# A change to a kernel

A Trainium2 kernel in Tile for eight cores. Each change is traced through the code before it is run; then its result is given, and at the end why.

## The inputs

From the reference program:

~~~python
kernel_name = 'mk_seq_postln_d1_jaxref_r4_d93ed7'
~~~

The reference program's inputs, by name, type and shape, before any split over the cores:

~~~text
L0_attn_x: bfloat16 [2, 2048, 256]
L0_attn_w_dw: bfloat16 [256, 3]
L0_attn_w_pw: bfloat16 [256, 256]
L0_attn_w_qkv: bfloat16 [768, 256]
L0_attn_w_o: bfloat16 [256, 256]
L0_attn_w_gate: bfloat16 [256, 256]
L0_attn_b_gate: bfloat16 [256]
L0_attn_ln_g: bfloat16 [256]
L0_attn_ln_b: bfloat16 [256]
L0_attn_w_moe_gate: bfloat16 [4, 256]
L0_attn_w1: bfloat16 [4, 1024, 256]
L0_attn_b1: bfloat16 [4, 1024]
L0_attn_w2: bfloat16 [4, 256, 1024]
L0_attn_b2: bfloat16 [4, 256]
L0_ffn_W_router: bfloat16 [256, 8]
L0_ffn_b_router: bfloat16 [8]
L0_ffn_W1: bfloat16 [8, 256, 1024]
L0_ffn_b1: bfloat16 [8, 1024]
L0_ffn_W2: bfloat16 [8, 1024, 256]
L0_ffn_b2: bfloat16 [8, 256]
~~~

## The kernel

This version passes the check below. Parts that the changes do not touch are left out, as marked.

~~~python
import numpy as np
import ml_dtypes
import concourse.bass as bass
from concourse import mybir
from concourse.libnrt import PhysicalAddress, logical_to_physical_core_id
from concourse.kernels.custom_comms.operand import get_peer_info
BF = mybir.dt.bfloat16
F32 = mybir.dt.float32
I32 = mybir.dt.int32
U32 = mybir.dt.uint32
ACT = mybir.ActivationFunctionType
ALU = mybir.AluOpType
AX = mybir.AxisListType
ENGT = mybir.EngineType
NOSYNC = mybir.DependencyInfo(mybir.DependencyClass.NoSync, mybir.DependencyReason.DATA)
ALL8 = [list(range(8))]
NPBF = ml_dtypes.bfloat16
T = 512
NB = 4
D = 256
HB = 2
HT = 256
def input_shard_spec():
    return {
        "L0_attn_w1": (("core_a", "core_b"), "hbm", None),
        "L0_attn_w2": (("core_a", "core_b"), None, "hbm"),
    }
def _tables():
    inv = 1.0 / 10000.0 ** (np.arange(0, 16, 2, dtype=np.float64) / 16)
    pos = np.arange(2048, dtype=np.float64)
    th = pos[None, :] * inv[:, None]
    d = np.arange(128)
    i = (d % 16) // 2
# ... lines 34 to 42 left out
    bd = bd.reshape(128, 136)
    causal = (np.arange(128)[:, None] <= np.arange(128)[None, :]).astype(np.float32)
    ident = np.eye(128)
    z = np.zeros((128, 128))
    rot = np.zeros((128, 128))
    for q in range(64):
        rot[2 * q + 1, 2 * q] = -1.0
        rot[2 * q, 2 * q + 1] = 1.0
    id2 = np.concatenate([ident, rot], axis=1)
    con1 = np.concatenate(
        [np.tile(causal, (1, 4)), np.tile((causal - 1) * 1e30, (1, 4)), bd, bd], axis=1
    )
    con2 = np.concatenate(
        [
            z, ident, z,
            np.triu(np.ones((128, 128)), 1),
            np.ones((128, 128)),
            np.arange(1, 257)[None, :].repeat(128, 0),
            np.stack([np.arange(1, 129), np.zeros(128)], 1)[:, None, :].repeat(8, 1).reshape(128, 16),
            np.stack([np.arange(129, 257), np.zeros(128)], 1)[:, None, :].repeat(8, 1).reshape(128, 16),
        ],
        axis=1,
    )
    even = ((d // 16) % 2 == 0).astype(np.float32)
    conf = np.concatenate([ident, np.arange(8)[None, :].repeat(128, 0)], axis=1).astype(np.float32)
    pc = np.zeros((8, 128, 12), np.float32)
    for p in range(8):
        pc[p, :, 0] = 0.0 if p % 4 == 0 else 1.0
        pc[p, :, 1] = 1.0 - pc[p, :, 0]
        pc[p, :, 2] = even
        pc[p, :, 3] = 1 - even
        for r in range(8):
            pc[p, :, 4 + r] = 1.0 if (r // 4 == p // 4 and r < p) else 0.0
    return cs.astype(NPBF), id2.astype(NPBF), con1.astype(NPBF), con2.astype(NPBF), conf, pc
def _peer(arm, q):
    ph = logical_to_physical_core_id(arm.logical - arm.logical % 8 + q, arm.node_id_4)
    return PhysicalAddress.from_phys(ph, node_id=arm.node_id_4)
def _engines(src, dst):
    return bin(get_peer_info(src, dst).peer_dma_mask).count("1")
def kernel(tc, ins, outs):
    from contextlib import ExitStack
    with ExitStack() as es:
        _body(tc, ins, outs, es)
def _body(tc, ins, outs, es):
    nc = tc.nc
    V, S, G, PE = nc.vector, nc.scalar, nc.gpsimd, nc.tensor
# ... lines 89 to 94 left out
    pc_d = nc.inline_tensor(pc_np.reshape(8 * 128, 12), name="pc_tab")
    cp = es.enter_context(tc.sbuf_pool(name="cp", bufs=1))
    wk = es.enter_context(tc.sbuf_pool(name="wk", bufs=2))
    ps = es.enter_context(tc.psum_pool(name="ps", bufs=1))
    def ct(shape, dt, name, tag=None):
        return cp.tile(shape, dt, name=name, tag=tag or name)
    def wt(shape, dt, name, tag=None, bufs=2):
        return wk.tile(shape, dt, name=name, tag=tag or name, bufs=bufs)
    def pmm(shape, dt=F32):
        return ps.tile(shape, dt, name="mm", tag="mm", bufs=3)
    def ptr(shape, dt=BF):
        return ps.tile(shape, dt, name="tr", tag="tr", bufs=3)
    def pacc(shape, dt=F32):
        return ps.tile(shape, dt, name="acc", tag="acc", bufs=1)
    def pfa(shape, dt=F32):
        return ps.tile(shape, dt, name="fa", tag="fa", bufs=1)
    def behind(m, first):
        tc.add_manual_dep(m.ins, first.ins.name, NOSYNC, reason="first write of the bank")
    pid = nc.sync.partition_id()
    x = ins["L0_attn_x"].rearrange("b t d -> (b t) d")
# ... lines 115 to 160 left out
    br_b = ct([128, 8], BF, "br_b")
    nc.sync.dma_start(out=br_b[:], in_=ins["L0_ffn_b_router"].rearrange("(a d) -> a d", a=1).to_broadcast([128, 8]))
    ident = idt[:, 0:128]
    rot = idt[:, 128:256]
    cmask = con1[:, 0:512]
    negm = con1[:, 512:1024]
    bd2 = con1[:, 1024:1296]
    ones_r0 = con1[:, 0:128]
    id0 = con2[:, 0:384]
    tri = con2[:, 384:512]
    ones128 = con2[:, 512:640]
    iota1 = con2[:, 640:896]
    tokc = con2[:, 896:928].rearrange("p (a e two) -> p a e two", a=2, two=2)
    identf = conf[:, 0:128]
# ... lines 175 to 185 left out
    for _ in range(10):
        PE.matmul(wu[:], zbf[:, 0:128], zbf[:], start=True, stop=True)
    wdf = ct([128, 2, 3], F32, "wdf")
    V.tensor_copy(wdf[:], wdw[:])
    wpd = ct([128, 3, 2, D], BF, "wpd")
    tp = ptr([128, 2, 2, 128])
    for k in range(2):
        for b in range(2):
            PE.transpose(tp[:, k, b, :], wpn[:, b, k * 128 : k * 128 + 128], ident)
    for k in range(2):
        for j in range(3):
            src = tp[:, k].rearrange("p b t -> p (b t)")
            if (k * 3 + j) % 2 == 0:
                V.tensor_scalar(wpd[:, j, k, :], src, wdf[:, k, j : j + 1], None, ALU.mult)
            else:
                S.activation(wpd[:, j, k, :], src, ACT.Copy, scale=wdf[:, k, j : j + 1])
    wqT = ct([128, 2, 768], BF, "wqT", "wqT")
    wrT = ct([128, 2, 512], BF, "wrT")
    def qkw(which):
        lo = which * 2
        for mat, dst, eng in ((ident, wqT, V.tensor_copy), (rot, wrT, S.copy)):
            if which == 2 and mat is rot:
                continue
            tp = ptr([128, 2, 2, 128], F32)
            for k in range(2):
                for b in range(2):
                    PE.matmul(tp[:, k, b, :], wqn[:, lo + b, k * 128 : k * 128 + 128], mat, start=True, stop=True)
            eng(dst[:, :, lo * 128 : lo * 128 + 256], tp[:].rearrange("p k b t -> p k (b t)"))
# ... lines 214 to 238 left out
    W8a = ct([128, 8, 1024], BF, "W8a")
    W8b = ct([128, 8, 1024], BF, "W8b")
    def share(i):
        tp = ptr([128, 1024])
        if i == 0:
            for k in range(2):
                for fb in range(4):
                    PE.transpose(tp[:, k * 512 + fb * 128 : k * 512 + fb * 128 + 128], w1s[:, fb, k * 128 : k * 128 + 128], ident)
        else:
            for fb in range(4):
                for k in range(2):
                    PE.transpose(tp[:, fb * 256 + k * 128 : fb * 256 + k * 128 + 128], w2s[:, k, fb * 128 : fb * 128 + 128], ident)
        V.tensor_copy(wsh[:, i, 0:512], tp[:, 0:512])
        S.copy(wsh[:, i, 512:1024], tp[:, 512:1024])
    def share_send(i):
        dst = (W8a, W8b)[i]
        with tc.collective(replica_groups=ALL8, shared_outs=[dst[:]], sems=1) as cc:
            inc = cc.remote_dma_broadcast_einops(dst[:], wsh[:, i, :], remote_sem=cc.sems[0], repeat="R p f -> S p R f")
            cc.wait_inc(cc.sems[0], inc, acquire=[dst[:]])
# ... lines 258 to 291 left out
        p_ = pacc([128, D])
# ... lines 293 to 302 left out
    def state(n):
        p_ = pacc([128, 2, 136])
        for c in range(2):
            for b in range(n):
                PE.matmul(p_[:, c, :], kt[:, b, c * 128 : c * 128 + 128], va[:, b, c * 8 : c * 8 + 8, :].rearrange("p h m -> p (h m)"), start=(b == 0), stop=(b == n - 1))
        return p_
    p_ = state(NB)
# ... lines 310 to 324 left out
        p_ = state(j + 1)
# ... lines 326 to 334 left out
    vc = ct([128, 128], F32, "vc")
# ... lines 336 to 340 left out
    wr = ct([128, 2, 8], F32, "wr")
    V.tensor_copy(wr[:], wr_b[:])
    br = ct([128, 8], F32, "br")
# ... lines 344 to 348 left out
        p_ = pmm([128, D])
# ... lines 350 to 354 left out
    hT = ct([128, 2, T], BF, "hT", "xT")
    gw = ct([128, NB, 4], F32, "gw")
    acc = ct([128, NB, D], F32, "acc")
    gwp = ct([128, NB, 128], BF, "gwp")
    G.memset(gwp[:].rearrange("p b e -> p (b e)"), 0.0)
    def rstd(mv, n):
        rs = wt([128, n], F32, "brs%d" % n)
        V.tensor_scalar(rs[:], mv, 1e-5, None, ALU.add)
        G.tensor_tensor(rs[:], rs[:], nhalf[:, 0:n], ALU.pow)
        return rs
    def stats(mv, src):
        st = wt([128, 6], F32, "bst")
        V.bn_stats(st[:], src)
        V.bn_aggr(mv, st[:])
    A = {}
    def blk(b):
        return slice(b * 128, b * 128 + 128)
# ... lines 372 to 394 left out
    for c in range(2):
        V.tensor_tensor(
            sp[:, c * 136 : c * 136 + 136].rearrange("p (h m) -> p h m", m=17),
            bd2[:, 0:136].rearrange("p (h m) -> p h m", m=17),
            pre[:, c * 17 : c * 17 + 17].unsqueeze(1).to_broadcast([128, 8, 17]),
            ALU.mult,
        )
    w1f = ct([128, 16, 1024], BF, "w1f")
    w2f = ct([128, 64, D], BF, "w2f")
    V.tensor_copy(w1f[0:1, :, 0], W8b[0:1, 7, 0:16])
    V.tensor_copy(w2f[0:1, 0:64:8, 0], W8b[0:1, 6, 0:8])
    for e in range(8):
        nc.sync.dma_start(out=w1f[:, e * 2 : e * 2 + 2, :], in_=ins["L0_ffn_W1"][e].rearrange("(k p) f -> p k f", p=128))
        nc.sync.dma_start(out=w2f[:, e * 8 : e * 8 + 8, :], in_=ins["L0_ffn_W2"][e].rearrange("(b p) d -> p b d", p=128))
    def values(b):
        bs = blk(b)
        sT = A["sT", b]
        av = (pacc if b % 2 == 0 else pfa)([128, 272])
        first = PE.matmul(av[:], ident, zbf[:, 0:272], start=True, stop=False, skip_group_check=True)
        if b > 0:
            for c in range(2):
                PE.matmul(av[:, c * 136 : c * 136 + 136], qT[:, c, bs], sl[:, b - 1, c * 136 : c * 136 + 136], start=False, stop=False, skip_group_check=True)
        for i in range(4):
            for c in range(2):
                for j in range(2):
                    h = c * 8 + i * 2 + j
                    PE.matmul(av[:, h * 17 : h * 17 + 17], sT[:, i, (c * 2 + j) * 128 : (c * 2 + j) * 128 + 128], va[:, b, h, :], start=False, stop=False, skip_group_check=True)
        for c in range(2):
            PE.matmul(av[:, c * 136 : c * 136 + 136], qT[:, c, bs], sp[:, c * 136 : c * 136 + 136], start=False, stop=(c == 1), skip_group_check=True)
        avv = av[:].rearrange("p (h m) -> p h m", m=17)
        rd = wt([128, 16], F32, "rd")
        V.tensor_scalar(rd[:], avv[:, :, 16], 1e-6, None, ALU.add)
        V.reciprocal(rd[:], rd[:])
        at = wt([128, 16, 16], BF, "at")
        V.tensor_tensor(at[:], avv[:, :, 0:16], rd[:].unsqueeze(2).to_broadcast([128, 16, 16]), ALU.mult)
        A["at", b] = at
    def output(b):
        at = A["at", b]
        tp = ptr([128, 2, 128])
        for k in range(2):
            PE.transpose(tp[:, k, :], at[:].rearrange("p h m -> p (h m)")[:, k * 128 : k * 128 + 128], ident)
        aT = wt([128, 2, 128], BF, "aT")
        S.copy(aT[:], tp[:])
        po = pmm([128, 2, D])
        for k in range(2):
            PE.matmul(po[:, 0, :], aT[:, k, :], woT[:, k, :], start=(k == 0), stop=(k == 1), skip_group_check=True)
        for k in range(2):
            PE.matmul(po[:, 1, k * 128 : k * 128 + 128], x1T[:, k, 1 + b * 128 : 129 + b * 128], ident, start=True, stop=True, skip_group_check=True)
        go = wt([128, D], F32, "go", "rpz")
        V.scalar_tensor_tensor(go[:], gate[:, b, :], 1.0, po[:, 0, :], ALU.add, ALU.mult)
        V.tensor_tensor(x2[:, b, :], go[:], po[:, 1, :], ALU.add)
        if b % 2 == 0:
            A["mv", b // 2] = wt([128, 2, 2], F32, "bmv")
        stats(A["mv", b // 2][:, b % 2, :], x2[:, b, :])
    def hidden(hf):
        mv = A["mv", hf]
        rs = rstd(mv[:, :, 1], 2)
        nb = wt([128, 2], F32, "nb")
        V.scalar_tensor_tensor(nb[:], mv[:, :, 0], -1.0, rs[:], ALU.mult, ALU.mult)
        for i in range(2):
            b = hf * HB + i
            bs = blk(b)
            xh = wt([128, D], BF, "xh")
            if i == 0:
                S.activation(xh[:], x2[:, b, :], ACT.Identity, bias=nb[:, i : i + 1], scale=rs[:, i : i + 1])
            else:
                V.tensor_scalar(xh[:], x2[:, b, :], rs[:, i : i + 1], nb[:, i : i + 1], ALU.mult, ALU.add)
            tp = ptr([128, 2, 128])
            for k in range(2):
                PE.transpose(tp[:, k, :], xh[:, k * 128 : k * 128 + 128], ident)
            V.tensor_scalar(hT[:, 0, bs], tp[:, 0, :], vc[:, 112:113], vc[:, 114:115], ALU.mult, ALU.add)
            S.activation(hT[:, 1, bs], tp[:, 1, :], ACT.Identity, bias=vc[:, 115:116], scale=vc[:, 113:114])
    def gating(hf):
        b0 = hf * HB
        bb = slice(b0, b0 + 2)
        lp = ptr([128, 2, 4], F32)
        for i in range(2):
            for k in range(2):
                PE.matmul(lp[:, i, :], hT[:, k, (b0 + i) * 128 : (b0 + i) * 128 + 128], wmg[:, k, :], start=(k == 0), stop=(k == 1))
        mx = wt([128, 2], F32, "mx")
        V.tensor_reduce(mx[:], lp[:], AX.X, ALU.max)
        lg = wt([128, 2, 4], F32, "lg")
        V.tensor_tensor(lg[:], lp[:], mx[:].unsqueeze(2).to_broadcast([128, 2, 4]), ALU.subtract)
        th = wt([128, 2, 4], F32, "th")
        S.activation(th[:], lg[:], ACT.Tanh, scale=0.5)
        de = wt([128, 2, 4], F32, "de")
        V.tensor_scalar(de[:], th[:], -1.0, 1.0, ALU.mult, ALU.add)
        V.reciprocal(de[:], de[:])
        ex = wt([128, 2, 4], F32, "ex")
        V.scalar_tensor_tensor(ex[:], th[:], 1.0, de[:], ALU.add, ALU.mult)
        sm = wt([128, 2], F32, "sm")
        V.tensor_reduce(sm[:], ex[:], AX.X, ALU.add)
        V.reciprocal(sm[:], sm[:])
        V.tensor_tensor(gw[:, bb, :], ex[:], sm[:].unsqueeze(2).to_broadcast([128, 2, 4]), ALU.mult)
        V.tensor_copy(gwp[:, bb, 0:4], gw[:, bb, :])
        tp = ptr([128, 2, 128])
        for i in range(2):
            PE.transpose(tp[:, i, :], gwp[:, b0 + i, :], ident)
        gT = wt([128, 2, 128], BF, "gT")
        S.copy(gT[:], tp[:])
        p_ = pmm([128, 2, D])
        for i in range(2):
            PE.matmul(p_[:, i, :], gT[:, i, :], b2a[:], start=True, stop=False)
            PE.matmul(p_[:, i, :], ident, x_tok[:, b0 + i, :], start=False, stop=True)
        for i in range(2):
            V.tensor_tensor(acc[:, b0 + i, :], p_[:, i, :], x2[:, b0 + i, :], ALU.add)
    hids = {}
    def moe1(hf, e):
        t0 = hf * HT
        hid = wt([128, 8, HT], BF, "hid", "st4", 4)
        for fp in range(4):
            p_ = pmm([128, 2, HT])
            for u in range(2):
                fb = fp * 2 + u
                R, fi = 2 * e + fb // 4, fb % 4
                for k in range(2):
                    PE.matmul(p_[:, u, :], W8a[:, R, k * 512 + fi * 128 : k * 512 + fi * 128 + 128], hT[:, k, t0 : t0 + HT], start=(k == 0), stop=(k == 1))
                S.activation(hid[:, fb, :], p_[:, u, :], ACT.Silu, bias=vc[:, e * 8 + fb : e * 8 + fb + 1])
        hids[hf, e] = hid
    def moe2(hf, e):
        hid = hids.pop((hf, e))
        y = pacc([128, 2, D])
        for i in range(2):
            b = hf * HB + i
            for fb in range(8):
                R, fi = 2 * e + fb // 4, fb % 4
                PE.matmul(y[:, i, :], hid[:, fb, i * 128 : i * 128 + 128], W8b[:, R, fi * 256 : fi * 256 + 256], start=(fb == 0), stop=(fb == 7))
            V.scalar_tensor_tensor(acc[:, b, :], y[:, i, :], gw[:, b, e : e + 1], acc[:, b, :], ALU.mult, ALU.add)
    x3 = ct([128, NB, D], F32, "x3", "kTm")
    x3b = ct([128, NB, D], BF, "x3b", "qT")
    wgt = ct([128, NB, 8], F32, "wgt")
    mine = ct([128, NB, D], BF, "mine", "kt")
    ENG = {"P": (PE, ENGT.PE), "A": (S, ENGT.Activation), "V": (V, ENGT.DVE)}
    yTs = ct([128, 3, 2, HT], BF, "yTs", "wqT")
    G.memset(yTs[:].rearrange("p i a b -> p (i a b)"), 0.0)
    TW = ct([128, 2, 2, 8, 2], BF, "TW")
    for hf in range(2):
        G.tensor_copy(TW[:, hf], tokc)
    regs = {}
    for key, (eng, _) in ENG.items():
# ... lines 535 to 538 left out
        st = eng.alloc_register("st" + key)
        eng.reg_mov(st, 256 if key == "A" else 128)
        regs[key] = (one, two, st)
    def normed(hf, dst):
        b0 = hf * HB
        mv = wt([128, 2, 2], F32, "bmv2")
        for i in range(2):
            stats(mv[:, i, :], acc[:, b0 + i, :])
        rs = rstd(mv[:, :, 1], 2)
        for i in range(2):
            V.tensor_scalar(dst[:, b0 + i, :], acc[:, b0 + i, :], mv[:, i, 0:1], rs[:, i : i + 1], ALU.subtract, ALU.mult)
    def route(hf):
        b0 = hf * HB
        normed(hf, x3)
        m8 = wt([128, 2, 8], F32, "m8")
        i8 = wt([128, 2, 8], U32, "i8")
        for i in range(2):
            b = b0 + i
            G.tensor_copy(x3b[:, b, :], x3[:, b, :])
            tpf = ptr([128, 2, 128], F32)
            for k in range(2):
                PE.transpose(tpf[:, k, :], x3[:, b, k * 128 : k * 128 + 128], identf)
            x3Tf = wt([128, 2, 128], F32, "x3Tf", "rpt")
            S.copy(x3Tf[:], tpf[:])
            lp = ptr([128, 8], F32)
            for k in range(2):
                PE.matmul(lp[:], x3Tf[:, k, :], wr[:, k, :], start=(k == 0), stop=(k == 1))
            lo = wt([128, 8], F32, "lo")
            V.tensor_tensor(lo[:], lp[:], br[:], ALU.add)
            V.max(m8[:, i, :], lo[:])
            V.max_index(i8[:, i, :], m8[:, i, :], lo[:])
        i8f = wt([128, 2, 2], F32, "i8f")
        V.tensor_copy(i8f[:], i8[:, :, 0:2])
        df = wt([128, 2], F32, "df")
        V.tensor_tensor(df[:], m8[:, :, 1], m8[:, :, 0], ALU.subtract)
        tt = wt([128, 2], F32, "tt")
        S.activation(tt[:], df[:], ACT.Tanh, scale=0.5)
        ww = wt([128, 2, 2], F32, "ww")
        V.tensor_scalar(ww[:, :, 1], tt[:], 0.5, 0.5, ALU.mult, ALU.add)
        V.tensor_scalar(ww[:, :, 0], tt[:], -0.5, 0.5, ALU.mult, ALU.add)
        wa = wt([128, 2, 2, 8], F32, "wa")
        for i in range(2):
            for j in range(2):
                V.tensor_scalar(wa[:, j, i, :], iota8, i8f[:, i, j : j + 1], ww[:, i, j : j + 1], ALU.is_equal, ALU.mult)
        V.tensor_tensor(wgt[:, b0 : b0 + 2, :], wa[:, 0], wa[:, 1], ALU.add)
        M = wt([128, 2, 8], BF, "M")
        V.tensor_scalar(M[:], wgt[:, b0 : b0 + 2, :], 0.0, None, ALU.is_gt)
        cn = ptr([128, 8], F32)
        for i in range(2):
            PE.matmul(cn[:], ones128, M[:, i, :], start=(i == 0), stop=(i == 1))
        rk = ptr([128, 2, 8], F32)
        PE.matmul(rk[:].rearrange("p a e -> p (a e)"), tri, M[:].rearrange("p a e -> p (a e)"), start=True, stop=False, skip_group_check=True)
        PE.matmul(rk[:, 1, :], ones128, M[:, 0, :], start=False, stop=True, skip_group_check=True)
        cnt = wt([1, 16], I32, "cnt")
        V.tensor_scalar(cnt[:, 0:8], cn[0:1, :], 1.0, None, ALU.max)
        ov = wt([1, 8], F32, "ov")
        V.tensor_scalar(ov[:], cn[0:1, :], 128.0, 127.0, ALU.is_gt, ALU.mult)
        V.tensor_scalar(cnt[:, 8:16], ov[:], 1.0, None, ALU.add)
        r1 = wt([128, 2, 8], F32, "r1")
        V.scalar_tensor_tensor(r1[:], rk[:], 1.0, M[:], ALU.add, ALU.mult)
        V.tensor_copy(TW[:, hf, :, :, 1], wgt[:, b0 : b0 + 2, :])
        sh = {}
        for key, (eng, et) in ENG.items():
            one, two, st = regs[key]
            _, v = nc.values_load_multi_w_load_instructions(cnt[0:1, 0:16], engines=(et,), min_val=1, max_val=256, skip_runtime_bounds_check_because="counts of 256 tokens, at least one")
            r0 = hf * 16
            for g in range(0, 8, 4):
                eng.move_shape([eng.shape_register(r0 + g + i) for i in range(4)], [[(one, v[g + i]), (one, one), (one, one), (one, one)] for i in range(4)])
                w = v[0:8] if key == "A" else v[8:16]
                eng.move_shape([eng.shape_register(r0 + 8 + g + i) for i in range(4)], [[(one, w[g + i]), (st, two), (one, one), (one, one)] for i in range(4)])
            sh[key] = [(eng.shape_register(r0 + e), eng.shape_register(r0 + 8 + e)) for e in range(8)]
        tw = wt([128, 2, 8, 2], F32, "tw")
        return {"r1": r1, "sh": sh, "tw": tw, "hf": hf}
    def gather(q, e):
        hf, sh, r1 = q["hf"], q["sh"], q["r1"]
        b0 = hf * HB
        P = wt([128, 2, HT], BF, "P", "rp0", 4)
        for tb in range(2):
            V.tensor_scalar(P[:, tb, :], iota1, r1[:, tb, e : e + 1], None, ALU.is_equal)
        xp = ptr([128, 2, HT], F32)
        for k in range(2):
            for tb in range(2):
                PE.matmul(xp[:, k, :].shape_from_register(sh["P"][e][0]), x3b[:, b0 + tb, k * 128 : k * 128 + 128], P[:, tb, :].shape_from_register(sh["P"][e][0]), start=(tb == 0), stop=(tb == 1))
        xe = wt([128, 2, HT], BF, "xe", "rp1", 3)
        S.activation(xe[:].shape_from_register(sh["A"][e][1]), xp[:].shape_from_register(sh["A"][e][1]), ACT.Copy)
        twp = ptr([128, 2, 2], F32)
        for sb in range(2):
            for tb in range(2):
                PE.matmul(twp[:, sb, :], P[:, tb, sb * 128 : sb * 128 + 128], TW[:, hf, tb, e, :], start=(tb == 0), stop=(tb == 1))
        V.tensor_copy(q["tw"][:, :, e, :], twp[:])
        q["xe", e] = xe
    def up(q, e):
        hf, sh, tw, xe = q["hf"], q["sh"], q["tw"], q["xe", e]
        n1 = {k: sh[k][e][0] for k in sh}
        hid = wt([128, 8, HT], BF, "hid", "st4", 4)
        for fp in range(4):
            p_ = pmm([128, 2, HT])
            for u in range(2):
                fb = fp * 2 + u
                for k in range(2):
                    PE.matmul(p_[:, u, :].shape_from_register(n1["P"]), w1f[:, e * 2 + k, fb * 128 : fb * 128 + 128], xe[:, k, :].shape_from_register(n1["P"]), start=(k == 0), stop=(k == 1))
                bias = vc[:, 32 + e * 8 + fb : 33 + e * 8 + fb]
                if u == 0:
                    S.activation(hid[:, fb, :].shape_from_register(n1["A"]), p_[:, u, :].shape_from_register(n1["A"]), ACT.Relu, bias=bias)
                else:
                    V.tensor_scalar(hid[:, fb, :].shape_from_register(n1["V"]), p_[:, u, :].shape_from_register(n1["V"]), bias, 0.0, ALU.add, ALU.max)
        PT = wt([128, HT], BF, "PT", None, 4)
        V.tensor_scalar(PT[:], iota1, tw[:, 0, e, 0:1], tw[:, 0, e, 1:2], ALU.is_equal, ALU.mult)
        PT2 = wt([128, HT], BF, "PT2", None, 4)
        G.tensor_scalar(PT2[:], iota1, tw[:, 1, e, 0:1], tw[:, 1, e, 1:2], ALU.is_equal, ALU.mult)
        q["up", e] = (hid, PT, PT2)
    def down(q, e):
        sh = q["sh"]
        hid = q["up", e][0]
        n1 = {k: sh[k][e][0] for k in sh}
        yT = yTs[:, e % 3]
        yp = pacc([128, 2, HT])
        for k in range(2):
            for fb in range(8):
                PE.matmul(yp[:, k, :].shape_from_register(n1["P"]), w2f[:, e * 8 + fb, k * 128 : k * 128 + 128], hid[:, fb, :].shape_from_register(n1["P"]), start=(fb == 0), stop=(fb == 7))
            bias = vc[:, 96 + e * 2 + k : 97 + e * 2 + k]
            if k == 0:
                S.activation(yT[:, k, :].shape_from_register(n1["A"]), yp[:, k, :].shape_from_register(n1["A"]), ACT.Identity, bias=bias)
            else:
                V.tensor_scalar(yT[:, k, :].shape_from_register(n1["V"]), yp[:, k, :].shape_from_register(n1["V"]), bias, None, ALU.add)
    def comb(q, e):
        sh = q["sh"]
        n2 = {k: sh[k][e][1] for k in sh}
        _, PT, PT2 = q["up", e]
        yT = yTs[:, e % 3]
        if e == 0:
            q["fa"] = pfa([128, 2, D])
            PE.matmul(q["fa"][:].rearrange("p a d -> p (a d)"), zbf[:, 0:128], zbf[:], start=True, stop=False, skip_group_check=True)
        fa = q["fa"]
        ys = ptr([128, 2, 2, 128], F32)
        for k in range(2):
            PE.matmul(ys[:, 0, k, :], yT[:, k, 0:128], ident, start=True, stop=True)
        for k in range(2):
            PE.matmul(ys[:, 1].shape_from_register(n2["P"]), yT[:, k, 128:256], id0[:, 128 - 128 * k : 384 - 128 * k].rearrange("p (a s) -> p a s", a=2).shape_from_register(n2["P"]), start=(k == 0), stop=(k == 1))
        yb = wt([128, 2, 2, 128], BF, "yb", "rpm")
        S.copy(yb[:, 0], ys[:, 0])
        V.tensor_copy(yb[:, 1].shape_from_register(n2["V"]), ys[:, 1].shape_from_register(n2["V"]))
        for tb in range(2):
            PE.matmul(fa[:, tb, :], PT[:, tb * 128 : tb * 128 + 128], yb[:, 0].rearrange("p a s -> p (a s)"), start=False, stop=False, skip_group_check=True)
            PE.matmul(fa[:, tb, :].rearrange("p (a s) -> p a s", a=2).shape_from_register(n2["P"]), PT2[:, tb * 128 : tb * 128 + 128], yb[:, 1].shape_from_register(n2["P"]), start=False, stop=(e == 7), skip_group_check=True)
    allo = W8a[:].rearrange("p r (b d) -> p r b d", b=NB)
    orow = outs[0].rearrange("b (r c p) d -> p (b r) c d", r=4, c=NB, p=128)
    def finish(q):
        hf, fa = q["hf"], q["fa"]
        b0 = hf * HB
        bb = slice(b0, b0 + 2)
        for tb in range(2):
            V.tensor_tensor(acc[:, b0 + tb, :], fa[:, tb, :], x3[:, b0 + tb, :], ALU.add)
        normed(hf, mine)
        G.tensor_copy(allo[:, 0, bb], mine[:, bb])
        with tc.collective(replica_groups=ALL8, shared_outs=[allo[:, :, bb]], sems=1, alternate_barrier_sems=(hf == 1)) as cc:
            for arm in tc.SwitchCoreId([ENGT.Pool], n=256):
                r = arm.logical % 8
                if r != 0:
                    me = get_peer_info(arm.pa, _peer(arm, 0))
                    cc.remote_dma(allo[:, r, bb], mine[:, bb], remote_sem=cc.sems[0], pid=me.peer_pid, routing_id=me.peer_routing_id, dma_engine_mask=me.peer_dma_mask)
                else:
                    cc.wait_entry_barrier(synchronizes=[allo[:, :, bb]])
                    cc.wait_inc(cc.sems[0], sum(_engines(_peer(arm, q_), arm.pa) for q_ in range(1, 8)), acquire=[allo[:, :, bb]])
        for c in range(b0, b0 + 2):
            nc.sync.dma_start(out=orow[:, :, c, :], in_=allo[:, :, c])
    values(0)
    values(1)
    output(0)
    output(1)
    values(2)
    hidden(0)
    values(3)
    output(2)
    moe1(0, 0)
    output(3)
    gating(0)
    hidden(1)
    Q = {}
    stages = [lambda i: gather(Q[i // 8], i % 8), lambda i: up(Q[i // 8], i % 8), lambda i: down(Q[i // 8], i % 8), lambda i: comb(Q[i // 8], i % 8)]
    lag = [2, 1, 0, -1]
    def step(i):
        for f, d in zip(stages, lag):
            if 0 <= i + d < 16:
                f(i + d)
    for e in range(1, 4):
        moe1(0, e)
        if e == 1:
            gating(1)
        moe2(0, e - 1)
    moe1(1, 0)
    moe2(0, 3)
    Q[0] = route(0)
    moe1(1, 1)
    moe2(1, 0)
    step(-2)
    moe1(1, 2)
    moe2(1, 1)
    step(-1)
    moe1(1, 3)
    moe2(1, 2)
    step(0)
    moe2(1, 3)
    Q[1] = route(1)
    for i in range(1, 17):
        step(i)
        if i == 8:
            finish(Q[0])
    finish(Q[1])
~~~

## The check

Each version is built for the chip and then run in the instruction-level simulator with its race detector on. The run must end, and the outputs must be finite and agree with the reference within bounds. A version can fail by a data race, a semaphore race, a deadlock, NaN or inf, wrong values, a read of memory that it has not written, or a refusal by the build. The simulator fills memory that was never written with NaN and refuses most reads of bytes that still belong to an earlier tile. Tile gives a tile its slot at its first write; tiles of one tag take their slots in the order in which the code first writes them, while other ready work may be reordered; a deadlock over slots is found when the kernel is built.

## Change 1, to the kernel above

~~~diff
--- before.py
+++ after.py
@@ -103,9 +103,9 @@
     def pmm(shape, dt=F32):
         return ps.tile(shape, dt, name="mm", tag="mm", bufs=3)
     def ptr(shape, dt=BF):
-        return ps.tile(shape, dt, name="tr", tag="tr", bufs=3)
+        return ps.tile(shape, dt, name="tr", tag="tr", bufs=2)
     def pacc(shape, dt=F32):
-        return ps.tile(shape, dt, name="acc", tag="acc", bufs=1)
+        return ps.tile(shape, dt, name="acc", tag="acc", bufs=2)
     def pfa(shape, dt=F32):
         return ps.tile(shape, dt, name="fa", tag="fa", bufs=1)
     def behind(m, first):
@@ -498,27 +498,31 @@
             PE.matmul(p_[:, i, :], ident, x_tok[:, b0 + i, :], start=False, stop=True)
         for i in range(2):
             V.tensor_tensor(acc[:, b0 + i, :], p_[:, i, :], x2[:, b0 + i, :], ALU.add)
-    hids = {}
-    def moe1(hf, e):
+    H = {}
+    def moe_up(m, c):
+        hf, e = divmod(m, 4)
         t0 = hf * HT
-        hid = wt([128, 8, HT], BF, "hid", "st4", 4)
-        for fp in range(4):
-            p_ = pmm([128, 2, HT])
-            for u in range(2):
-                fb = fp * 2 + u
-                R, fi = 2 * e + fb // 4, fb % 4
-                for k in range(2):
-                    PE.matmul(p_[:, u, :], W8a[:, R, k * 512 + fi * 128 : k * 512 + fi * 128 + 128], hT[:, k, t0 : t0 + HT], start=(k == 0), stop=(k == 1))
-                S.activation(hid[:, fb, :], p_[:, u, :], ACT.Silu, bias=vc[:, e * 8 + fb : e * 8 + fb + 1])
-        hids[hf, e] = hid
-    def moe2(hf, e):
-        hid = hids.pop((hf, e))
-        y = pacc([128, 2, D])
-        for i in range(2):
-            b = hf * HB + i
-            for fb in range(8):
-                R, fi = 2 * e + fb // 4, fb % 4
-                PE.matmul(y[:, i, :], hid[:, fb, i * 128 : i * 128 + 128], W8b[:, R, fi * 256 : fi * 256 + 256], start=(fb == 0), stop=(fb == 7))
+        if c == 0:
+            H[m] = wt([128, 8, HT], BF, "hid", "st4", 4)
+        hid = H[m]
+        p_ = pmm([128, 2, HT])
+        for u in range(2):
+            fb = c * 2 + u
+            R, fi = 2 * e + fb // 4, fb % 4
+            for k in range(2):
+                PE.matmul(p_[:, u, :], W8a[:, R, k * 512 + fi * 128 : k * 512 + fi * 128 + 128], hT[:, k, t0 : t0 + HT], start=(k == 0), stop=(k == 1))
+            S.activation(hid[:, fb, :], p_[:, u, :], ACT.Silu, bias=vc[:, e * 8 + fb : e * 8 + fb + 1])
+    def moe_down(m, c):
+        hf, e = divmod(m, 4)
+        if c == 0:
+            H["y", m] = pacc([128, 2, D])
+        hid, y = H[m], H["y", m]
+        i = c // 2
+        b = hf * HB + i
+        for fb in range(c % 2 * 4, c % 2 * 4 + 4):
+            R, fi = 2 * e + fb // 4, fb % 4
+            PE.matmul(y[:, i, :], hid[:, fb, i * 128 : i * 128 + 128], W8b[:, R, fi * 256 : fi * 256 + 256], start=(fb == 0), stop=(fb == 7))
+        if c % 2 == 1:
             V.scalar_tensor_tensor(acc[:, b, :], y[:, i, :], gw[:, b, e : e + 1], acc[:, b, :], ALU.mult, ALU.add)
     x3 = ct([128, NB, D], F32, "x3", "kTm")
     x3b = ct([128, NB, D], BF, "x3b", "qT")
@@ -544,35 +548,47 @@
         mv = wt([128, 2, 2], F32, "bmv2")
         for i in range(2):
             stats(mv[:, i, :], acc[:, b0 + i, :])
+            yield
         rs = rstd(mv[:, :, 1], 2)
+        yield
+        yield
         for i in range(2):
             V.tensor_scalar(dst[:, b0 + i, :], acc[:, b0 + i, :], mv[:, i, 0:1], rs[:, i : i + 1], ALU.subtract, ALU.mult)
-    def route(hf):
+        yield
+    def route(hf, q):
         b0 = hf * HB
-        normed(hf, x3)
+        yield from normed(hf, x3)
         m8 = wt([128, 2, 8], F32, "m8")
         i8 = wt([128, 2, 8], U32, "i8")
+        x3Tf = [wt([128, 2, 128], F32, "x3Tf", "rpt") for _ in range(2)]
         for i in range(2):
             b = b0 + i
             G.tensor_copy(x3b[:, b, :], x3[:, b, :])
             tpf = ptr([128, 2, 128], F32)
             for k in range(2):
                 PE.transpose(tpf[:, k, :], x3[:, b, k * 128 : k * 128 + 128], identf)
-            x3Tf = wt([128, 2, 128], F32, "x3Tf", "rpt")
-            S.copy(x3Tf[:], tpf[:])
-            lp = ptr([128, 8], F32)
-            for k in range(2):
-                PE.matmul(lp[:], x3Tf[:, k, :], wr[:, k, :], start=(k == 0), stop=(k == 1))
-            lo = wt([128, 8], F32, "lo")
-            V.tensor_tensor(lo[:], lp[:], br[:], ALU.add)
-            V.max(m8[:, i, :], lo[:])
-            V.max_index(i8[:, i, :], m8[:, i, :], lo[:])
+            yield
+            S.copy(x3Tf[i][:], tpf[:])
+        lp = ptr([128, 2, 8], F32)
+        for i in range(2):
+            yield
+            for k in range(2):
+                PE.matmul(lp[:, i, :], x3Tf[i][:, k, :], wr[:, k, :], start=(k == 0), stop=(k == 1))
+        yield
+        lo = wt([128, 2, 8], F32, "lo")
+        V.tensor_tensor(lo[:], lp[:], br[:].unsqueeze(1).to_broadcast([128, 2, 8]), ALU.add)
+        for i in range(2):
+            V.max(m8[:, i, :], lo[:, i, :])
+        df = wt([128, 2], F32, "df")
+        V.tensor_tensor(df[:], m8[:, :, 1], m8[:, :, 0], ALU.subtract)
+        for i in range(2):
+            V.max_index(i8[:, i, :], m8[:, i, :], lo[:, i, :])
         i8f = wt([128, 2, 2], F32, "i8f")
         V.tensor_copy(i8f[:], i8[:, :, 0:2])
-        df = wt([128, 2], F32, "df")
-        V.tensor_tensor(df[:], m8[:, :, 1], m8[:, :, 0], ALU.subtract)
+        yield
         tt = wt([128, 2], F32, "tt")
         S.activation(tt[:], df[:], ACT.Tanh, scale=0.5)
+        yield
         ww = wt([128, 2, 2], F32, "ww")
         V.tensor_scalar(ww[:, :, 1], tt[:], 0.5, 0.5, ALU.mult, ALU.add)
         V.tensor_scalar(ww[:, :, 0], tt[:], -0.5, 0.5, ALU.mult, ALU.add)
@@ -583,20 +599,25 @@
         V.tensor_tensor(wgt[:, b0 : b0 + 2, :], wa[:, 0], wa[:, 1], ALU.add)
         M = wt([128, 2, 8], BF, "M")
         V.tensor_scalar(M[:], wgt[:, b0 : b0 + 2, :], 0.0, None, ALU.is_gt)
-        cn = ptr([128, 8], F32)
-        for i in range(2):
-            PE.matmul(cn[:], ones128, M[:, i, :], start=(i == 0), stop=(i == 1))
-        rk = ptr([128, 2, 8], F32)
-        PE.matmul(rk[:].rearrange("p a e -> p (a e)"), tri, M[:].rearrange("p a e -> p (a e)"), start=True, stop=False, skip_group_check=True)
-        PE.matmul(rk[:, 1, :], ones128, M[:, 0, :], start=False, stop=True, skip_group_check=True)
+        V.tensor_copy(TW[:, hf, :, :, 1], wgt[:, b0 : b0 + 2, :])
+        yield
+        yield
+        cr = ptr([128, 3, 8], F32)
+        first = PE.matmul(cr[:, 0:2, :].rearrange("p a e -> p (a e)"), tri, M[:].rearrange("p a e -> p (a e)"), start=True, stop=False, skip_group_check=True)
+        behind(PE.matmul(cr[:, 1, :], ones128, M[:, 0, :], start=False, stop=False, skip_group_check=True), first)
+        for i in range(2):
+            behind(PE.matmul(cr[:, 2, :], ones128, M[:, i, :], start=False, stop=(i == 1), skip_group_check=True), first)
+        yield
         cnt = wt([1, 16], I32, "cnt")
-        V.tensor_scalar(cnt[:, 0:8], cn[0:1, :], 1.0, None, ALU.max)
+        V.tensor_scalar(cnt[:, 0:8], cr[0:1, 2, :], 1.0, None, ALU.max)
         ov = wt([1, 8], F32, "ov")
-        V.tensor_scalar(ov[:], cn[0:1, :], 128.0, 127.0, ALU.is_gt, ALU.mult)
+        V.tensor_scalar(ov[:], cr[0:1, 2, :], 128.0, 127.0, ALU.is_gt, ALU.mult)
         V.tensor_scalar(cnt[:, 8:16], ov[:], 1.0, None, ALU.add)
         r1 = wt([128, 2, 8], F32, "r1")
-        V.scalar_tensor_tensor(r1[:], rk[:], 1.0, M[:], ALU.add, ALU.mult)
-        V.tensor_copy(TW[:, hf, :, :, 1], wgt[:, b0 : b0 + 2, :])
+        V.scalar_tensor_tensor(r1[:], cr[:, 0:2, :], 1.0, M[:], ALU.add, ALU.mult)
+        q["r1"] = r1
+        yield
+        yield
         sh = {}
         for key, (eng, et) in ENG.items():
             one, two, st = regs[key]
@@ -607,89 +628,122 @@
                 w = v[0:8] if key == "A" else v[8:16]
                 eng.move_shape([eng.shape_register(r0 + 8 + g + i) for i in range(4)], [[(one, w[g + i]), (st, two), (one, one), (one, one)] for i in range(4)])
             sh[key] = [(eng.shape_register(r0 + e), eng.shape_register(r0 + 8 + e)) for e in range(8)]
-        tw = wt([128, 2, 8, 2], F32, "tw")
-        return {"r1": r1, "sh": sh, "tw": tw, "hf": hf}
-    def gather(q, e):
-        hf, sh, r1 = q["hf"], q["sh"], q["r1"]
-        b0 = hf * HB
+        q.update(sh=sh, hf=hf)
+        yield
+    def onehot(i):
+        q, e = Q[i // 8], i % 8
         P = wt([128, 2, HT], BF, "P", "rp0", 4)
         for tb in range(2):
-            V.tensor_scalar(P[:, tb, :], iota1, r1[:, tb, e : e + 1], None, ALU.is_equal)
+            V.tensor_scalar(P[:, tb, :], iota1, q["r1"][:, tb, e : e + 1], None, ALU.is_equal)
+        q["P", e] = P
+    def gather_x(i):
+        q, e = Q[i // 8], i % 8
+        n1 = q["sh"]["P"][e][0]
+        b0, P = q["hf"] * HB, q["P", e]
         xp = ptr([128, 2, HT], F32)
         for k in range(2):
             for tb in range(2):
-                PE.matmul(xp[:, k, :].shape_from_register(sh["P"][e][0]), x3b[:, b0 + tb, k * 128 : k * 128 + 128], P[:, tb, :].shape_from_register(sh["P"][e][0]), start=(tb == 0), stop=(tb == 1))
+                PE.matmul(xp[:, k, :].shape_from_register(n1), x3b[:, b0 + tb, k * 128 : k * 128 + 128], P[:, tb, :].shape_from_register(n1), start=(tb == 0), stop=(tb == 1))
         xe = wt([128, 2, HT], BF, "xe", "rp1", 3)
-        S.activation(xe[:].shape_from_register(sh["A"][e][1]), xp[:].shape_from_register(sh["A"][e][1]), ACT.Copy)
+        n2 = q["sh"]["A"][e][1]
+        S.activation(xe[:].shape_from_register(n2), xp[:].shape_from_register(n2), ACT.Copy)
+        q["xe", e] = xe
+    def gather_t(i):
+        q, e = Q[i // 8], i % 8
+        P = q["P", e]
         twp = ptr([128, 2, 2], F32)
         for sb in range(2):
             for tb in range(2):
-                PE.matmul(twp[:, sb, :], P[:, tb, sb * 128 : sb * 128 + 128], TW[:, hf, tb, e, :], start=(tb == 0), stop=(tb == 1))
-        V.tensor_copy(q["tw"][:, :, e, :], twp[:])
-        q["xe", e] = xe
-    def up(q, e):
-        hf, sh, tw, xe = q["hf"], q["sh"], q["tw"], q["xe", e]
+                PE.matmul(twp[:, sb, :], P[:, tb, sb * 128 : sb * 128 + 128], TW[:, q["hf"], tb, e, :], start=(tb == 0), stop=(tb == 1))
+        tw = wt([128, 2, 2], F32, "tw", None, 3)
+        q["tw", e] = (tw, twp)
+    def scatter(i):
+        q, e = Q[i // 8], i % 8
+        tw, twp = q["tw", e]
+        V.tensor_copy(tw[:], twp[:])
+        PT = wt([128, HT], BF, "PT", None, 4)
+        V.tensor_scalar(PT[:], iota1, tw[:, 0, 0:1], tw[:, 0, 1:2], ALU.is_equal, ALU.mult)
+        PT2 = wt([128, HT], BF, "PT2", None, 4)
+        G.tensor_scalar(PT2[:], iota1, tw[:, 1, 0:1], tw[:, 1, 1:2], ALU.is_equal, ALU.mult)
+        q["PT", e] = (PT, PT2)
+    def up(i, c):
+        q, e = Q[i // 8], i % 8
+        sh = q["sh"]
+        xe = q["xe", e]
         n1 = {k: sh[k][e][0] for k in sh}
-        hid = wt([128, 8, HT], BF, "hid", "st4", 4)
-        for fp in range(4):
-            p_ = pmm([128, 2, HT])
-            for u in range(2):
-                fb = fp * 2 + u
-                for k in range(2):
-                    PE.matmul(p_[:, u, :].shape_from_register(n1["P"]), w1f[:, e * 2 + k, fb * 128 : fb * 128 + 128], xe[:, k, :].shape_from_register(n1["P"]), start=(k == 0), stop=(k == 1))
-                bias = vc[:, 32 + e * 8 + fb : 33 + e * 8 + fb]
-                if u == 0:
-                    S.activation(hid[:, fb, :].shape_from_register(n1["A"]), p_[:, u, :].shape_from_register(n1["A"]), ACT.Relu, bias=bias)
-                else:
-                    V.tensor_scalar(hid[:, fb, :].shape_from_register(n1["V"]), p_[:, u, :].shape_from_register(n1["V"]), bias, 0.0, ALU.add, ALU.max)
-        PT = wt([128, HT], BF, "PT", None, 4)
-        V.tensor_scalar(PT[:], iota1, tw[:, 0, e, 0:1], tw[:, 0, e, 1:2], ALU.is_equal, ALU.mult)
-        PT2 = wt([128, HT], BF, "PT2", None, 4)
-        G.tensor_scalar(PT2[:], iota1, tw[:, 1, e, 0:1], tw[:, 1, e, 1:2], ALU.is_equal, ALU.mult)
-        q["up", e] = (hid, PT, PT2)
-    def down(q, e):
+        if c == 0:
+            q["hid", e] = wt([128, 8, HT], BF, "hid", "st4", 4)
+        hid = q["hid", e]
+        p_ = pmm([128, 2, HT])
+        for u in range(2):
+            fb = c * 2 + u
+            for k in range(2):
+                PE.matmul(p_[:, u, :].shape_from_register(n1["P"]), w1f[:, e * 2 + k, fb * 128 : fb * 128 + 128], xe[:, k, :].shape_from_register(n1["P"]), start=(k == 0), stop=(k == 1))
+            bias = vc[:, 32 + e * 8 + fb : 33 + e * 8 + fb]
+            if u == 0:
+                S.activation(hid[:, fb, :].shape_from_register(n1["A"]), p_[:, u, :].shape_from_register(n1["A"]), ACT.Relu, bias=bias)
+            else:
+                V.tensor_scalar(hid[:, fb, :].shape_from_register(n1["V"]), p_[:, u, :].shape_from_register(n1["V"]), bias, 0.0, ALU.add, ALU.max)
+    def down(i, c):
+        q, e = Q[i // 8], i % 8
         sh = q["sh"]
-        hid = q["up", e][0]
+        hid = q["hid", e]
         n1 = {k: sh[k][e][0] for k in sh}
         yT = yTs[:, e % 3]
-        yp = pacc([128, 2, HT])
-        for k in range(2):
-            for fb in range(8):
-                PE.matmul(yp[:, k, :].shape_from_register(n1["P"]), w2f[:, e * 8 + fb, k * 128 : k * 128 + 128], hid[:, fb, :].shape_from_register(n1["P"]), start=(fb == 0), stop=(fb == 7))
+        if c == 0:
+            q["yp", e] = pacc([128, 2, HT])
+        yp = q["yp", e]
+        k = c // 2
+        for fb in range(c % 2 * 4, c % 2 * 4 + 4):
+            PE.matmul(yp[:, k, :].shape_from_register(n1["P"]), w2f[:, e * 8 + fb, k * 128 : k * 128 + 128], hid[:, fb, :].shape_from_register(n1["P"]), start=(fb == 0), stop=(fb == 7))
+        if c % 2 == 1:
             bias = vc[:, 96 + e * 2 + k : 97 + e * 2 + k]
             if k == 0:
                 S.activation(yT[:, k, :].shape_from_register(n1["A"]), yp[:, k, :].shape_from_register(n1["A"]), ACT.Identity, bias=bias)
             else:
                 V.tensor_scalar(yT[:, k, :].shape_from_register(n1["V"]), yp[:, k, :].shape_from_register(n1["V"]), bias, None, ALU.add)
-    def comb(q, e):
-        sh = q["sh"]
-        n2 = {k: sh[k][e][1] for k in sh}
-        _, PT, PT2 = q["up", e]
+    def turn(i):
+        q, e = Q[i // 8], i % 8
+        n2 = q["sh"]["P"][e][1]
         yT = yTs[:, e % 3]
+        ys = ptr([128, 2, 2, 128], F32)
+        for k in range(2):
+            PE.matmul(ys[:, 0, k, :], yT[:, k, 0:128], ident, start=True, stop=True)
+        for k in range(2):
+            PE.matmul(ys[:, 1].shape_from_register(n2), yT[:, k, 128:256], id0[:, 128 - 128 * k : 384 - 128 * k].rearrange("p (a s) -> p a s", a=2).shape_from_register(n2), start=(k == 0), stop=(k == 1))
+        q["ys", e] = ys
+    def turned(i):
+        q, e = Q[i // 8], i % 8
+        n2 = q["sh"]["V"][e][1]
+        ys = q["ys", e]
+        yb = wt([128, 2, 2, 128], BF, "yb", "rpm", 2)
+        S.copy(yb[:, 0], ys[:, 0])
+        V.tensor_copy(yb[:, 1].shape_from_register(n2), ys[:, 1].shape_from_register(n2))
+        q["yb", e] = yb
+    def comb(i):
+        q, e = Q[i // 8], i % 8
+        n2 = q["sh"]["P"][e][1]
+        PT, PT2 = q["PT", e]
+        yb = q["yb", e]
         if e == 0:
             q["fa"] = pfa([128, 2, D])
             PE.matmul(q["fa"][:].rearrange("p a d -> p (a d)"), zbf[:, 0:128], zbf[:], start=True, stop=False, skip_group_check=True)
         fa = q["fa"]
-        ys = ptr([128, 2, 2, 128], F32)
-        for k in range(2):
-            PE.matmul(ys[:, 0, k, :], yT[:, k, 0:128], ident, start=True, stop=True)
-        for k in range(2):
-            PE.matmul(ys[:, 1].shape_from_register(n2["P"]), yT[:, k, 128:256], id0[:, 128 - 128 * k : 384 - 128 * k].rearrange("p (a s) -> p a s", a=2).shape_from_register(n2["P"]), start=(k == 0), stop=(k == 1))
-        yb = wt([128, 2, 2, 128], BF, "yb", "rpm")
-        S.copy(yb[:, 0], ys[:, 0])
-        V.tensor_copy(yb[:, 1].shape_from_register(n2["V"]), ys[:, 1].shape_from_register(n2["V"]))
         for tb in range(2):
             PE.matmul(fa[:, tb, :], PT[:, tb * 128 : tb * 128 + 128], yb[:, 0].rearrange("p a s -> p (a s)"), start=False, stop=False, skip_group_check=True)
-            PE.matmul(fa[:, tb, :].rearrange("p (a s) -> p a s", a=2).shape_from_register(n2["P"]), PT2[:, tb * 128 : tb * 128 + 128], yb[:, 1].shape_from_register(n2["P"]), start=False, stop=(e == 7), skip_group_check=True)
+            PE.matmul(fa[:, tb, :].rearrange("p (a s) -> p a s", a=2).shape_from_register(n2), PT2[:, tb * 128 : tb * 128 + 128], yb[:, 1].shape_from_register(n2), start=False, stop=(e == 7), skip_group_check=True)
     allo = W8a[:].rearrange("p r (b d) -> p r b d", b=NB)
     orow = outs[0].rearrange("b (r c p) d -> p (b r) c d", r=4, c=NB, p=128)
     def finish(q):
         hf, fa = q["hf"], q["fa"]
         b0 = hf * HB
-        bb = slice(b0, b0 + 2)
         for tb in range(2):
             V.tensor_tensor(acc[:, b0 + tb, :], fa[:, tb, :], x3[:, b0 + tb, :], ALU.add)
-        normed(hf, mine)
+            yield
+        yield from normed(hf, mine)
+    def deliver(hf):
+        b0 = hf * HB
+        bb = slice(b0, b0 + 2)
         G.tensor_copy(allo[:, 0, bb], mine[:, bb])
         with tc.collective(replica_groups=ALL8, shared_outs=[allo[:, :, bb]], sems=1, alternate_barrier_sems=(hf == 1)) as cc:
             for arm in tc.SwitchCoreId([ENGT.Pool], n=256):
@@ -710,38 +764,53 @@
     hidden(0)
     values(3)
     output(2)
-    moe1(0, 0)
     output(3)
     gating(0)
     hidden(1)
-    Q = {}
-    stages = [lambda i: gather(Q[i // 8], i % 8), lambda i: up(Q[i // 8], i % 8), lambda i: down(Q[i // 8], i % 8), lambda i: comb(Q[i // 8], i % 8)]
-    lag = [2, 1, 0, -1]
-    def step(i):
-        for f, d in zip(stages, lag):
-            if 0 <= i + d < 16:
-                f(i + d)
-    for e in range(1, 4):
-        moe1(0, e)
-        if e == 1:
-            gating(1)
-        moe2(0, e - 1)
-    moe1(1, 0)
-    moe2(0, 3)
-    Q[0] = route(0)
-    moe1(1, 1)
-    moe2(1, 0)
-    step(-2)
-    moe1(1, 2)
-    moe2(1, 1)
-    step(-1)
-    moe1(1, 3)
-    moe2(1, 2)
-    step(0)
-    moe2(1, 3)
-    Q[1] = route(1)
-    for i in range(1, 17):
-        step(i)
-        if i == 8:
-            finish(Q[0])
-    finish(Q[1])
+    gating(1)
+    Q = {0: {}, 1: {}}
+    side = []
+    def slot(n=1):
+        for _ in range(n):
+            if side and next(side[0], side) is side:
+                side.pop(0)
+    def drain():
+        while side:
+            slot()
+    def at(f, i, *a):
+        if 0 <= i < 16:
+            f(i, *a)
+    with tc.manual_schedule(engines={ENGT.PE, ENGT.Activation, ENGT.DVE}):
+        for m in range(-1, 8):
+            if m == 4:
+                side.append(route(0, Q[0]))
+            for c in range(4):
+                if m + 1 < 8:
+                    moe_up(m + 1, c)
+                if m >= 0:
+                    moe_down(m, c)
+                slot(2)
+        drain()
+        side.append(route(1, Q[1]))
+        onehot(0)
+        onehot(1)
+        for i in range(-3, 18):
+            at(scatter, i + 1)
+            at(turned, i - 2)
+            if i >= -2:
+                at(onehot, i + 4)
+            for c in range(4):
+                at(up, i + 1, c)
+                at(down, i, c)
+                slot()
+            at(gather_x, i + 3)
+            at(gather_t, i + 3)
+            at(comb, i - 2)
+            at(turn, i - 1)
+            slot()
+            if i == 9:
+                side.append(finish(Q[0]))
+        side.append(finish(Q[1]))
+        drain()
+    deliver(0)
+    deliver(1)
~~~

### Trace

1. Inventory of the diff, in order.
- `ptr` goes to `bufs=2` and `pacc` to `bufs=2`.
- `moe1`/`moe2` become `moe_up`/`moe_down` in quarters, with state in `H`.
- `normed`, `route` and `finish` become generators.
- `route` merges `lp` into one `[128, 2, 8]` tile, and `cn`/`rk` into `cr`. It moves `df` and the `TW` copy.
- `gather`/`up`/`down`/`comb` split into `onehot`, `gather_x`, `gather_t`, `scatter`, `up`, `down`, `turn`, `turned`, `comb`. `tw` becomes one small tile per expert, with 3 slots.
- `deliver` is separated from `finish`.
- The driver runs under `tc.manual_schedule` for PE, Activation and DVE, with side work in `slot()`.

2. PSUM space. Before: mm 3 + tr 3 + acc 1 + fa 1 = 8 banks. After: 3 + 2 + 2 + 1 = 8. The largest tiles, `[128, 2, HT]` F32, take 2 KiB, one bank. It fits.

3. MoE values. At m=-1 only `moe_up(0, c)` runs. At m=0, `moe_up(1, c)` and `moe_down(0, c)` run, so `H[0]` is complete. `moe_down` c=0,1 cover fb 0..7 for i=0, and c=2,3 for i=1. `start=(fb == 0)` for i=1 clears the bank's bits but not its data, and the i=0 group is finished by then. At m=7 `moe_up` is skipped. `gating(0)` and `gating(1)` are both issued before the block, so `gw` and `acc` have writers. Two `y` and at most two `hid` tiles are live. Closed.

4. Is `route(0)` early? It is appended at m=4, after `moe_down(3, 3)`, so `acc` of half 0 is final. `route(1)` is appended after m=7, and half 1 is final. `drain()` completes `Q[0]` before `onehot(0)`. `q["hf"]` and `q["sh"]` come from `q.update(sh=sh, hf=hf)`.

5. `cr` flags. The `tri` matmul with `start=True` clears the bank's bits and writes columns 0..15. The `cr[:, 1, :]` matmul adds to set bits. The first `cr[:, 2, :]` matmul finds its bits clear and overwrites; the second adds. PSUM writes land in issue order, as the Trainium skill's PSUM page says, and `behind` with the manual order keeps `first` first. `lp` holds two complete groups in succession, and the second start leaves the first's data. `max_index` still follows `max`. The values agree with the old code.

6. Slots of "tr" are the main suspicion: can PE wait for a slot whose release needs a later PE instruction? `twp(j)` is written at trip j-3 and read by `V.tensor_copy(tw[:], twp[:])` in `scatter(j)` at trip j-1. `ys(j)` is written at trip j+1 and read at j+2. So `twp(i+2)`, `twp(i+3)` and `ys(i-1)` overlap in the trace at the end of trip i: three tiles on two slots.

7. Steady trip 2. DVE first copies `twp(3)`, which frees a slot. PE, standing at `turn(0)` from trip 1, writes `ys(0)`. `turned(0)` on Activation and DVE reads it, and DVE has that after the scatter. `xp(5)` takes that slot, Activation frees it, and `twp(5)` takes it. `turn(1)` then waits for `twp(4)`, freed by the first DVE instruction of trip 3. DVE gets there after the evictions of `up(3)` and `down(2)`, whose matmuls precede `turn(1)` on PE. There is a wait but no cycle, provided the manual order is per engine, as `engines={...}` names it.

8. The first trips also carry `route(1)`, five slots each. Trip -3: pieces 1 to 4 (stats, rstd, an empty one), `xp(0)`, `twp(0)`, piece 5. Trip -2: `tpf` 0, `tpf` 1, the second `S.copy`, the first `lp` matmul, then `gather_x(1)`.
At that point `twp(0)` and `lp` hold both slots, and the reader of `lp` needs the second `lp` matmul, which stands behind `gather_x(1)` on PE. Only `twp(0)` can give way. DVE has `onehot(2)` and then `scatter(0)` of trip -1, neither waiting on the blocked PE. Its copy frees the slot; `xp(1)`, `twp(1)` and the second `lp` matmul follow.

9. Trip -1: the `lo` piece runs in the first slot and frees `lp`; `xp(2)` and `twp(2)` follow. The last slot writes `cr` while `twp(1)` and `twp(2)` are live. `scatter(1)` opens trip 0 on DVE before the `cnt` piece, so `cr` gets its slot. The count piece then frees it, and the registers load two slots later, in trip 0. Half 1 uses shape registers 16..31, apart from 0..15 still in use. No cycle here either.

10. Other rings.
- `P(j)` is last read at trip j-3, and `P(j+4)` is written at trip j.
- `xe(j)` is last read at j-1, and `xe(j+3)` is written at j.
- `PT(j)` is read at j+2, and `PT(j+4)` is written at j+3, after that `comb` on PE.
- `yb` has two slots: `comb(i-4)` precedes `turned(i-2)`.
- `yTs[e % 3]`: j=6 and j=8 share index 0; `turn(6)` is in trip 7, `down(8)` in trip 8. Stale columns are finite and meet zero weights in `PT`/`PT2`.

11. `fa` has one slot. `comb(7)` is in trip 9. `finish(Q[0])` is appended after that, and its two reads of `fa` go out in the first two slots of trip 10, before `comb(8)` starts the next `fa`. `route(1)` left `side` by trip 1. The last trip, 17, runs `turned(15)` and `comb(15)`, then `finish(Q[1])` is drained.

12. `deliver`. `allo` aliases `W8a`, whose last local reader is `moe_down`'s partner `moe_up(7)`. The root still calls `wait_entry_barrier` and waits for its increments. Halves are disjoint bytes, and the second collective still sets `alternate_barrier_sems`. `mine` is written by `normed` before the copy. Closed on the printed lines.

13. Setup with two tr slots: the printed `share`, `qkw`, `output`, `hidden` and `gating` each read a tr tile without needing a later one. `scores` is left out, so nothing is claimed of it.

14. Forecast: the riskiest place is `gather_x(1)` with `lp` and `twp(0)` holding both slots. It closes with `V.tensor_copy(tw[:], twp[:])` of `scatter(0)`, which waits for nothing behind PE's stall. No fault was found; what remains is a slot deadlock if the builder orders more strictly than per engine. A pass is expected.

Verdict before the run: it passes the check (chance of passing: 75 in 100).

### Result

The version passed the check.

## Why change 1 passed

A near version deadlocked:

~~~text
concourse.bass_interp.DeadlockException: Deadlock detected!
Tile PT2_1994 (needed by I-1995, InstTensorScalarPtr from kernel.py::667) is waiting for a slot of tag 'PT2' (without tag= or offset=, a tile's tag is its name) of pool 'wk' (bufs=4); all of that tag's slots are held by PT2_1577, PT2_1656, PT2_1843, PT2_1917.
Tile PT_1992 (needed by I-1993, InstTensorScalarPtr from kernel.py::665) is waiting for a slot of tag 'PT' (without tag= or offset=, a tile's tag is its name) of pool 'wk' (bufs=4); all of that tag's slots are held by PT_1575, PT_1654, PT_1841, PT_1915.
[cut]
~~~

From that version to this one:

~~~diff
--- before.py
+++ after.py
@@ -795,5 +795,5 @@
         onehot(0)
         onehot(1)
-        for i in range(-3, 19):
+        for i in range(-3, 18):
             at(scatter, i + 1)
             at(turned, i - 2)
@@ -806,8 +806,8 @@
             at(gather_x, i + 3)
             at(gather_t, i + 3)
-            at(comb, i - 3)
+            at(comb, i - 2)
             at(turn, i - 1)
             slot()
-            if i == 10:
+            if i == 9:
                 side.append(finish(Q[0]))
         side.append(finish(Q[1]))
~~~

The rule, from the task's statement of Tile and the code: with four slots held, a fifth `PT` needs a release of one of them, and in this kernel the first is released first, since `comb(0)` comes before the other combs. That PE, Activation and DVE each keep the written order under `manual_schedule` is read from its name and its `engines=` set.

`scatter(i + 1)` opens a trip and writes `PT`/`PT2`, four slots each; the reader is `comb`. With `at(comb, i - 2)`, `PT(0)` is written in trip -1 and last read at the end of trip 2. `PT(4)` is written at the start of trip 3, which stands after that read in the written order. VectorE may have to wait there for the slot, but `comb(0)` needs nothing that VectorE does after `scatter(4)`, so the wait ends.

The near version had `at(comb, i - 3)`: `comb(0)` stood at the end of trip 3, behind `scatter(4)`, while `PT(0)` to `PT(3)` held all four slots. The message fits: a `PT` and a `PT2` tile wait, each with four holders.

The rest of the cycle the excerpt does not name. Likely VectorE stops in `scatter(4)`, so its evictions of `up(4, c)` never come. The three "mm" banks fill, TensorE stops at `up(4, 3)`, and `comb(0)` is never reached.

The shortened loop, `range(-3, 18)`, still gives `comb(15)` in trip 17, and `if i == 9:` starts `finish(Q[0])` after `comb(7)` and before `comb(8)` in trip 10.

On a chip. No chip run of this version is shown, and a pass in the simulator leaves that open.

The trace in hindsight. The forecast was right. Step 10 decided it: "`PT(j)` is read at j+2, and `PT(j+4)` is written at j+3", which is the margin the near version lacked. Step 14 ranked `gather_x(1)` with `lp` and `twp(0)` as the riskiest place; the near run shows that the `PT` ring has no trip to spare either. The pass settles the doubts of steps 7 to 9 over the two "tr" slots and of step 14 over an order stricter than per engine. Step 13 left `scores` open, as its lines are not printed; the pass covers it.

To carry over. When a software pipeline is written in a fixed per-engine order, compare, for each ring of n slots whose tiles are released in the order of their first writes, the trip and position of the last read of tile j with those of the first write of tile j+n. If the read stands after that write, in the same trip or a later one, check whether its engine must first get something from the engine that waits for the slot.
